# A change to a kernel

A Trainium2 kernel in raw Bass. Each change is traced through the code before it is run; then its result is given, and at the end why.

## The inputs

From the reference program:

~~~python
kernel_name = 'mk_hybrid_d1_jaxref_r8_9f1d19'
~~~

The reference program's inputs, by name, type and shape:

~~~text
L0_attn_a_x: float32 [4, 512, 256]
L0_attn_a_Wq: float32 [256, 256]
L0_attn_a_bq: float32 [256]
L0_attn_a_Wk: float32 [256, 256]
L0_attn_a_bk: float32 [256]
L0_attn_a_Wv: float32 [256, 256]
L0_attn_a_bv: float32 [256]
L0_attn_a_Wo: float32 [256, 256]
L0_attn_a_bo: float32 [256]
L0_attn_b_Wv: float32 [256, 256]
L0_attn_b_Wg: float32 [256, 256]
L0_attn_b_bg: float32 [256]
L0_attn_b_Wq: float32 [256, 256]
L0_attn_b_bq: float32 [256]
L0_attn_b_Wo: float32 [256, 256]
L0_ffn_W1: float32 [1024, 256]
L0_ffn_W2: float32 [256, 1024]
L0_ffn_W3: float32 [1024, 256]
~~~

## The kernel

This version passes the check below. Parts that the changes do not touch are left out, as marked.

~~~python
from contextlib import ExitStack
import concourse.bass as bass
from concourse import mybir
F32 = mybir.dt.float32
F32R = mybir.dt.float32r
ALU = mybir.AluOpType
ACT = mybir.ActivationFunctionType
AX = mybir.AxisListType
P = 128
BATCH, SEQ, D = 4, 512, 256
HEADS, HD = 16, 16
HID = 1024
TT = SEQ // P
KD = D // P
GROUPS = 4
GH = HEADS // GROUPS
# ... lines 17 to 23 stand in the diff
EPS = 1e-5
DECAY = 0.95
MSCALE = float((1.0 - DECAY) ** 0.5)
QI, KI = 0, 1
def build(nc, x, wq, wk, wv, wo, bqk_d, bv, bo, mv_, mg, mq, bgq_d, mo, w1, w2, w3, ident_d, had_d, out):
    ctx = ExitStack()
    with ctx:
        def sb(name, shape, dt=F32):
            return ctx.enter_context(nc.sbuf_tensor(name, shape, dt))
        def sem(name):
            return ctx.enter_context(nc.semaphore(name))
        X = sb("X", [P, BATCH * TT, D])
        XNs = sb("XNs", [P, TT, D])
        xf = sb("xf", [P, KD, SEQ])
        xTh = sb("xTh", [P, 2, KD, SEQ], F32R)
        xTl = sb("xTl", [P, 2, KD, SEQ], F32R)
        ring = sb("ring", [P, GROUPS, 2, GH, SEQ], F32R)
        PR = sb("PR", [P, 8, SEQ])
        Vp = sb("Vp", [P, TT, HEADS, 2 * HD])
        vst = sb("vst", [P, TT, D])
        qf = sb("qf", [P, 2, SEQ])
        qh = sb("qh", [P, 2, SEQ], F32R)
        ql = sb("ql", [P, 2, SEQ], F32R)
        OT = sb("OT", [P, SEQ // 32, 32])
        OTn = sb("OTn", [P, SEQ // 32, 32])
        AOf = sb("AOf", [P, SEQ])
        AOh = sb("AOh", [P, GROUPS, SEQ], F32R)
        AOl = sb("AOl", [P, GROUPS, SEQ], F32R)
        WAh = sb("WAh", [P, 3, KD, D], F32R)
        WAl = sb("WAl", [P, 3, KD, D], F32R)
        WOh = sb("WOh", [P, GROUPS, D], F32R)
        WOl = sb("WOl", [P, GROUPS, D], F32R)
        bqk = sb("bqk", [P, 4])
        bgq = sb("bgq", [P, 4])
        bvt = sb("bvt", [P, D])
        bot = sb("bot", [P, D])
        ident = sb("ident", [P, P])
        had = sb("had", [P, P])
# ... lines 62 to 73 left out
        credit = sb("credit", [P, 1])
        PS = ctx.enter_context(nc.psum_tensor("PS", [P, 8, SEQ], F32))
# ... lines 76 to 96 stand in the diff
            sem(n) for n in ("s1_ready", "max_done", "mh_done", "ml_done", "mt_ready", "mscr_out"))
        mrow_in = [sem(f"mrow_in{g}") for g in range(GROUPS)]
# ... lines 99 to 105 stand in the diff
            sem(n) for n in ("bg_ready", "bq_ready", "bv_ready", "bsg_done", "bsq_done", "bst2_done", "scan_done",
                             "load_done", "lh_done", "ll_done"))
        out_done = sem("out_done")
# ... lines 109 to 121 left out
        def _(sp):
            xv = x.rearrange("b (t p) d -> b p t d", p=P)
            sp.dma_start(X[:, 0:TT, :], xv[0, :, :, :]).then_inc(x_in[0], DMA)
            for i, w in enumerate((wq, wk)):
                sp.dma_start(qf[:, i, :].rearrange("p (k n) -> p k n", k=KD),
# ... lines 127 to 143 stand in the diff
                         .broadcast_to([MROW - QROWS, GROUPS * 2 * GH, SEQ])).then_inc(fill_in, DMA)
            sp.wait_ge(one_done, 1)
# ... lines 146 to 151 stand in the diff
                for part, t in ((0, qh), (1, ql)):
                    sp.dma_start(qscr[b, qk, part, mt, :, :, :].rearrange("r h n -> (r h) n"),
                                 t[:, n % 2, :].bitcast(F32)).then_inc(scr_out[n % 2], DMA)
            def ring_load(b, g):
                mt, h0 = g // 2, GH * (g % 2)
                for qk in (QI, KI):
                    sp.wait_ge(scr_out[qk], 2 * DMA * (2 * b + mt + 1))
                    for a in range(2):
                        dst = ring[32 * a:32 * a + 32, g, qk, :, :].rearrange("p h n -> p (h n)").bitcast(F32)
                        if qk == QI:
                            src = qscr[b, qk, a, mt, :, h0:h0 + GH, :].rearrange("r h n -> r (h n)")
                            src = src.unsqueeze(0).broadcast_to([2, HD, GH * SEQ])
                        else:
                            src = qscr[b, qk, :, mt, :, h0:h0 + GH, :].rearrange("a r h n -> a r (h n)")
                        sp.dma_start(dst, src).then_inc(ring_in[g], DMA)
            def max_rows(b, g):
                sp.wait_ge(mt_ready, 4 * b + g + 1)
                sp.dma_start(mscr[g, :, :, :].rearrange("k c n -> c k n"), mT[:, :]).then_inc(mscr_out, DMA)
                sp.wait_ge(mscr_out, DMA * (4 * b + g + 1))
                sp.dma_start(ring[MROW:MROW + 2, g, QI, :, :].rearrange("p h n -> p (h n)").bitcast(F32),
# ... lines 172 to 188 stand in the diff
            ring_load(0, 1)
            for n in range(2, 4):
                scratch_out(0, n)
# ... lines 192 to 205 stand in the diff
                if k == 1 and not first:
                    sp.wait_ge(st_ready, SLOTS * b)
                    ring_load(b, 3)
# ... lines 209 to 221 stand in the diff
            for c in range(BATCH):
                sp.wait_ge(x_done, 2 * (BATCH + 2 * BATCH + c + 1))
                sp.dma_start(ov[c, :, :, :], X[:, c * TT:(c + 1) * TT, :]).then_inc(out_done, DMA)
            sp.wait_ge(out_done, DMA * BATCH)
        @block.tensor
        def _(pe):
            def mm(dst, lhsT, rhs, start, stop):
                return nc.tensor.matmul(dst, lhsT, rhs, start=start, stop=stop, skip_group_check=True)
            def split_mm(dst, pairs, start=True, stop=True):
                n = 3 * len(pairs)
                ops = [(l, r) for ll, lh, rl, rh in pairs for l, r in ((ll, rh), (lh, rl), (lh, rh))]
                for i, (l, r) in enumerate(ops):
                    last = mm(dst, l, r, start and i == 0, stop and i == n - 1)
                return last
            def ln_transpose(L, dt, bank):
                for t in range(TT):
                    last = nc.tensor.transpose(bank[:, t * P:(t + 1) * P], XNs[:, t, dt * P:(dt + 1) * P], ident[:, :])
# ... lines 239 to 259 stand in the diff
            def out_projection(b, half, part):
                ops = [(t, g, a, w) for t in range(2) for g in range(GROUPS)
                       for a, w in ((AOl, WOh), (AOh, WOl), (AOh, WOh))]
                for i in range(6 * part, 6 * part + 6):
                    t, g, a, w = ops[i]
                    tok = (2 * half + t) * P
                    last = mm(MB[:, t * D:(t + 1) * D], a[:, g, tok:tok + P], w[:, g, :], i % 12 == 0, i % 12 == 11)
                if part == 3:
                    last.then_inc(wo_ready, 1)
# ... lines 269 to 279 left out
            def score_kq(b, k, first):
                g, i = k // 16, k % 16
                kt, j = i // GH, i % GH
# ... lines 283 to 288 left out
            def weigh_values(b, g, kt, first=False):
                s = 4 * b + g
                pe.wait_ge(exp_done, 16 * s + 4 * kt + 4)
                if kt == 0:
                    pe.wait_ge(vp_ready, s + 1)
                    if not first:
                        pe.wait_ge(ot_done, s)
                for j in range(GH):
# ... lines 297 to 326 stand in the diff
                g, i = k // 16, k % 16
                score_kq(b, k, first)
# ... lines 329 to 333 left out
                if i % 4 == 2:
                    if i > 2:
                        weigh_values(b, g, i // 4 - 1, first and g == 0)
                    elif g:
# ... lines 338 to 381 stand in the diff
                w3h, w3l = (v.rearrange("p (k n) -> p k n", k=KD) for v in parts(W_LIN))
                w2h, w2l = (v.rearrange("p (f n) -> p f n", f=FT) for v in parts(W_DOWN))
                def down(f):
                    pe.wait_ge(hl_done, FT * f0 + f + 1)
                    for t in range(TT):
                        ts = slice(t * P, (t + 1) * P)
# ... lines 388 to 392 left out
                pe.wait_ge(x_lo, 2 * (n + BATCH + 1))
                for f in range(FT):
                    fs = slice(f * P, (f + 1) * P)
                    pe.wait_ge(hf_done, FT * f0 + f + 1)
# ... lines 397 to 402 stand in the diff
                        pe.wait_ge(xns_ready, n + BATCH + 2)
                        ln_transpose(n + 1, 0, PS[:, 6, :])
                        ln_transpose(n + 1, 1, PS[:, 7, :])
                down(FT - 1)
            def mem_chunk(n, par):
# ... lines 408 to 410 left out
                for m in range(KD):
# ... lines 412 to 414 left out
                    for w, ready in ((1, bg_ready), (2, bq_ready), (0, bv_ready)):
                        split_mm(PS[:, 3 * m + w, :],
                                 [(wl[:, w, k, ms_], wh[:, w, k, ms_]) + xt(par, k) for k in range(KD)])\
                            .then_inc(ready, 1)
# ... lines 419 to 425 stand in the diff
                        ts = slice(t * P, (t + 1) * P)
                        last = split_mm(PS[:, 6 + t // 2, t % 2 * D:(t % 2 + 1) * D],
                                        [(AOl[:, m, ts], AOh[:, m, ts], wl[:, 3, m, :], wh[:, 3, m, :])],
# ... lines 429 to 442 stand in the diff
            for c in range(BATCH):
                ffn_chunk(2, 2 * BATCH + c, BATCH + c, c % 2, c == BATCH - 1)
        @block.scalar
# ... lines 446 to 517 stand in the diff
            windows(act, slot, tail)
            def ffn_chunk(n, f0, par, last):
                for f in range(FT):
                    act.wait_ge(g_ready, FT * f0 + f + 1)
                    nc.scalar.activation(PR[:, f % 2, :], PS[:, f % 2, :], ACT.Silu).then_inc(sg_done, 1)
                    act.wait_ge(hf_done, FT * f0 + f + 3)
# ... lines 524 to 530 stand in the diff
                    act.wait_ge(bg_ready, KD * c0 + m + 1)
                    nc.scalar.activation(PR[:, m, :], PS[:, 3 * m + 1, :], ACT.Sigmoid, bias=bgq[:, m:m + 1]).then_inc(bsg_done, 1)
                    act.wait_ge(bq_ready, KD * c0 + m + 1)
# ... lines 534 to 540 stand in the diff
                for cc in range(2):
                    ffn_chunk(2 * i + cc, 2 * i + cc, cc, False)
# ... lines 543 to 548 left out
        def _(dve):
            def pause():
                nc.vector.memset(spare[:, :], 0.0)
            def statistics(X0, n0, count, n):
                for t in range(count):
                    last = nc.vector.bn_stats(bst[:, n0 + t, :], X[:, X0 + t, :])
                last.then_inc(bst_done, 1)
                dve.wait_ge(bst_done, n)
                pause()
                for t in range(count):
                    last = nc.vector.bn_aggr(mom[:, n0 + t, :], bst[:, n0 + t, :])
                last.then_inc(mom_done, 1)
            def normalise(X0, n0, L, fresh=False):
                if not fresh:
                    dve.wait_ge(lnT_ready, 2 * L)
                for t in range(TT):
                    last = nc.vector.tensor_scalar(XNs[:, t, :], X[:, X0 + t, :], mom[:, bass.ds(n0 + t, 1), 0],
                                                   rstd[:, bass.ds(n0 + t, 1)], ALU.subtract, ALU.mult)
# ... lines 567 to 574 stand in the diff
            for i in range(3):
                dve.wait_ge(whi_done, i + 1)
                raw = xf[:, 0, :] if i == 2 else qf[:, i, :]
                lo(WAl[:, i, :, :].rearrange("p k n -> p (k n)"), raw, WAh[:, i, :, :].rearrange("p k n -> p (k n)"))\
# ... lines 579 to 590 stand in the diff
                src, dst = (PR[:, 4 * h:4 * h + 4, :].rearrange("p a n -> p (a n)")
                            .rearrange("p (m u r) -> p m u r", u=2, r=r * D) for h in (st % 2, 1 - st % 2))
                if st:
# ... lines 594 to 609 stand in the diff
                pair = kk // 2 % 2
                nc.vector.tensor_reduce(mxr[:, i - 1:i + 1], PS[:, 2 + 2 * pair:4 + 2 * pair, :], AX.X, ALU.max)\
                    .then_inc(max_done, 1)
# ... lines 613 to 628 left out
            def outputs(s, first=False):
# ... lines 630 to 635 left out
                                        rec[:, :].unsqueeze(2).broadcast_to([P, SEQ // 32, HD]), ALU.mult)\
                    .then_inc(otn_done, 1)
# ... lines 638 to 651 stand in the diff
                        if kk % 16 == 15:
                            transpose_max(4 * b + kk // 16)
                    elif not last:
                        row_max(b + 1, kk - SLOTS)
                        if kk % 16 == 15:
# ... lines 657 to 682 stand in the diff
                    nc.vector.tensor_tensor(PR[:, 2 + f % 2, :], PR[:, f % 2, :], PS[:, 2 + f % 2, :], ALU.mult)\
                        .then_inc(hf_done, 1)
                    dve.wait_ge(hh_done, FT * f0 + f + 1)
                    lo(AOl[:, f % 2, :], PR[:, 2 + f % 2, :], AOh[:, f % 2, :]).then_inc(hl_done, 1)
                    if f == 1 and not last:
                        dve.wait_ge(x_done, 2 * (n + BATCH))
                        pause()
                        prepare(n, X0)
# ... lines 691 to 696 stand in the diff
                    dve.wait_ge(y_ready, 2 * n + half + 1)
                    v = X[:, bass.ds(c4 + 2 * half, 2), :].rearrange("p t n -> p (t n)")
                    nc.vector.tensor_tensor(v, v, PS[:, bank + half, :], ALU.add).then_inc(x_done, 1)
            def mem_chunk(n, c4, X0):
# ... lines 701 to 704 left out
                for m in range(KD):
# ... lines 706 to 721 left out
                    lo(AOl[:, m, :], store, AOh[:, m, :]).then_inc(ll_done, 1)
                add_output(n, c4, 6)
            def following(i, cc):
# ... lines 725 to 731 stand in the diff
            for c in range(BATCH):
                ffn_chunk(2 * BATCH + c, BATCH + c, TT * c, TT * ((c + 1) % BATCH), c == BATCH - 1)
        @block.gpsimd
        def _(pool):
# ... lines 736 to 742 left out
            def lo(dst, src, h):
                return nc.gpsimd.tensor_tensor(dst, src, h.bitcast(F32), ALU.subtract)
            def x_lo_part(L, dt, par):
                pool.wait_ge(x_hi, 2 * L + dt + 1)
                lo(xTl[:, par, dt, :], xf[:, dt, :], xTh[:, par, dt, :]).then_inc(x_lo, 1)
            def qk_lo_part(b, n):
                pool.wait_ge(qk_hi, 4 * b + n + 1)
                lo(ql[:, n % 2, :], qf[:, n % 2, :], qh[:, n % 2, :]).then_inc(qk_lo, 1)
            def place_values(b, g, fresh=False):
                pool.wait_ge(v_copied, 2 * b + 2)
                if not fresh:
                    pool.wait_ge(av_done, 16 * b + 4 * g - 12)
                cs = slice(g * GH * HD, (g + 1) * GH * HD)
                nc.gpsimd.tensor_tensor(Vp[:, :, GH * g:GH * (g + 1), 0:HD],
                                        vst[:, :, cs].rearrange("p t (h c) -> p t h c", c=HD),
                                        bvt[:, cs].rearrange("p (h c) -> p h c", c=HD).unsqueeze(1)
                                        .broadcast_to([P, TT, GH, HD]), ALU.add).then_inc(vp_ready, 1)
# ... lines 760 to 762 left out
            def add_bo(b):
                v = X[:, bass.ds(TT * b, TT), :]
                nc.gpsimd.tensor_tensor(v, v, bot[:, :].unsqueeze(1).broadcast_to([P, TT, D]), ALU.add).then_inc(bo_added, 1)
            nc.gpsimd.memset(mhalf[:, :], -0.5)
            nc.gpsimd.memset(eps[:, :], EPS).then_inc(pool_init, 1)
            nc.gpsimd.memset(Vp[:, :, :, HD:HD + 1], 1.0).then_inc(pool_init, 1)
# ... lines 769 to 778 stand in the diff
            reciprocal_deviation(TT, (BATCH - 1) * TT, 2)
            add_bo(0)
            def slot(b, k, first, last):
# ... lines 782 to 785 left out
                if k == 18 and not last:
                    pool.wait_ge(xns_ready, b + 2)
# ... lines 788 to 802 stand in the diff
                reciprocal_deviation(0, TT, n + 4)
# ... lines 804 to 820 left out
    bqk = np.stack([a["attn_a_bq"][order].reshape(KD, P), a["attn_a_bk"][order].reshape(KD, P)], 1).reshape(2 * KD, P).T
    bgq = np.concatenate([a["attn_b_bg"].reshape(KD, P), a["attn_b_bq"].reshape(KD, P)]).T
    had = np.ones((1, 1), np.float32)
    while had.shape[0] < P:
        had = np.block([[had, had], [had, -had]])
# ... lines 826 to 839 left out
~~~

## The check

Each version is built for the chip and then run in the instruction-level simulator with its race detector on. The run must end, and the outputs must be finite and agree with the reference within bounds. A version can fail by a data race, a semaphore race, a deadlock, NaN or inf, wrong values, a read of memory that it has not written, or a refusal by the build. The simulator fills memory that was never written with NaN and refuses most reads of bytes that still belong to an earlier tile.

## Change 1, to the kernel above

~~~diff
--- before.py
+++ after.py
@@ -17,7 +17,12 @@
 FT = HID // P
 SLOTS = GROUPS * TT * GH
 AHEAD = 24
-TURN = 17
+TURN = 18
+OUT_PE, OUT_ADD = (8, 13), (12, 17)
+LN_PE = (20, 22)
+QK_PE, QK_OUT, RING_IN = (25, 29, 33, 37), (29, 33, 37, 41), (34, 38, 49)
+V_PE, V_PLACE = (41, 45), (48, 49, 57)
+SPLIT_AT = (31, 33, 35, 37, 42, 44, 46, 48, 57, 59, 61, 63)
 QROWS = 4 * HD
 MROW = 96
 DMA = 16
@@ -76,21 +81,25 @@
         OB, MB = PS[:, 6, :], PS[:, 7, :]
         qscr = nc.dram_tensor("qk_scratch", [BATCH, 2, 2, 2, HD, HEADS // 2, SEQ], F32, kind="Internal").ap()
         mscr = nc.dram_tensor("max_scratch", [GROUPS, 2 * GH * TT, P // 32, 32], F32, kind="Internal").ap()
-        wscr = nc.dram_tensor("weight_scratch", [4, P, 2, KD * HID], F32, kind="Internal").ap()
+        wscr = nc.dram_tensor("weight_scratch", [4, P, KD * HID], F32, kind="Internal").ap()
         W_UP, W_LIN, W_DOWN, W_MEM = range(4)
         def parts(slot):
             v = ring[:, slot, :, :, :].rearrange("p a h n -> p a (h n)")
             return v[:, 0, :], v[:, 1, :]
+        def quarter(slot, i):
+            return tuple(v[:, i * SEQ:(i + 1) * SEQ] for v in parts(slot))
         x_in = [sem(f"x_in{b}") for b in range(BATCH)]
-        wqk_in, wv_in, wo_in, bias_in, const_in = (sem(n) for n in ("wqk_in", "wv_in", "wo_in", "bias_in", "const_in"))
-        raw_in = [sem("raw_in0"), sem("raw_in1")]
-        zero_done, one_done, pool_init, fill_in, whi_done, wlo_done, had_ready, had_copied, fly_done, lhi_done, llo_done, wout = (
-            sem(n) for n in ("zero_done", "one_done", "pool_init", "fill_in", "whi_done", "wlo_done", "had_ready", "had_copied", "fly_done",
-                             "lhi_done", "llo_done", "wout"))
-        bst_done, mom_done, veps_done, rstd_done, xns_ready, lnT_ready, x_hi, x_lo = (
-            sem(n) for n in ("bst_done", "mom_done", "veps_done", "rstd_done", "xns_ready", "lnT_ready", "x_hi", "x_lo"))
-        qk_ready, qk_hi, qk_lo, v_ready, v_copied, vp_ready, bo_added = (
-            sem(n) for n in ("qk_ready", "qk_hi", "qk_lo", "v_ready", "v_copied", "vp_ready", "bo_added"))
+        wqk_in, wv_in, wo_in, bias_in, ident_in, const_in = (sem(n) for n in ("wqk_in", "wv_in", "wo_in", "bias_in",
+                                                                          "ident_in", "const_in"))
+        w2_in = sem("w2_in")
+        zero_done, one_done, pool_init, fill_in, whi_done, wlo_done, had_ready, had_copied, fly_done = (
+            sem(n) for n in ("zero_done", "one_done", "pool_init", "fill_in", "whi_done", "wlo_done", "had_ready",
+                             "had_copied", "fly_done"))
+        bst_done, mom_done, veps_done, rstd_done, xns_ready, lnT_ready, x_f, x_hi, x_lo = (
+            sem(n) for n in ("bst_done", "mom_done", "veps_done", "rstd_done", "xns_ready", "lnT_ready", "x_f", "x_hi",
+                             "x_lo"))
+        qk_ready, qk_f, qk_hi, qk_lo, v_ready, v_copied, vp_ready, bo_added = (
+            sem(n) for n in ("qk_ready", "qk_f", "qk_hi", "qk_lo", "v_ready", "v_copied", "vp_ready", "bo_added"))
         scr_out = [sem("scr_out0"), sem("scr_out1")]
         ring_in = [sem(f"ring_in{g}") for g in range(GROUPS)]
         s1_ready, max_done, mh_done, ml_done, mt_ready, mscr_out = (
@@ -99,7 +108,9 @@
         st_ready, exp_done, av_done, ot_done, rec_done, otn_done, aof_ready, aoh_done, aol_done, wo_ready, x_done = (
             sem(n) for n in ("st_ready", "exp_done", "av_done", "ot_done", "rec_done", "otn_done", "aof_ready",
                              "aoh_done", "aol_done", "wo_ready", "x_done"))
+        scr_w = [sem(f"scr_w{g}") for g in range(4)]
         w_in = [sem(f"w_in{g}") for g in range(4)]
+        lhi_done, llo_done, mem_hi, mem_lo = (sem(n) for n in ("lhi_done", "llo_done", "mem_hi", "mem_lo"))
         g_ready, u_ready, sg_done, hf_done, hh_done, hl_done, y_ready = (
             sem(n) for n in ("g_ready", "u_ready", "sg_done", "hf_done", "hh_done", "hl_done", "y_ready"))
         bg_ready, bq_ready, bv_ready, bsg_done, bsq_done, bst2_done, scan_done, load_done, lh_done, ll_done = (
@@ -127,17 +138,15 @@
                              w.rearrange("(k p) n -> p k n", p=P)).then_inc(wqk_in, DMA)
             sp.dma_start(xf[:, 0, :].rearrange("p (k n) -> p k n", k=KD),
                          wv.rearrange("(k p) n -> p k n", p=P)).then_inc(wv_in, DMA)
-            sp.dma_start(ident[:, :], ident_d).then_inc(const_in, DMA)
-            sp.dma_start(had[:, :], had_d).then_inc(const_in, DMA)
+            sp.dma_start(ident[:, :], ident_d).then_inc(ident_in, DMA)
+            sp.dma_start(bqk[:, :], bqk_d).then_inc(bias_in, DMA)
             sp.dma_start(PR[:, 0:4, :].rearrange("p a (u n) -> p (a u) n", n=D),
-                         w2.rearrange("(f p) n -> p f n", p=P)).then_inc(raw_in[0], DMA)
+                         w2.rearrange("(f p) n -> p f n", p=P)).then_inc(w2_in, DMA)
+            sp.dma_start(had[:, :], had_d).then_inc(w2_in, DMA)
             sp.dma_start(vst[:, :, :], wo.rearrange("g p n -> p g n")).then_inc(wo_in, DMA)
-            sp.dma_start(bqk[:, :], bqk_d).then_inc(bias_in, DMA)
-            sp.dma_start(bgq[:, :], bgq_d).then_inc(bias_in, DMA)
-            sp.dma_start(bvt[:, :], bv.partition_broadcast(P)).then_inc(bias_in, DMA)
-            sp.dma_start(bot[:, :], bo.partition_broadcast(P)).then_inc(bias_in, DMA)
-            for b in range(1, BATCH):
-                sp.dma_start(X[:, b * TT:(b + 1) * TT, :], xv[b, :, :, :]).then_inc(x_in[b], DMA)
+            sp.dma_start(bvt[:, :], bv.partition_broadcast(P)).then_inc(const_in, DMA)
+            sp.dma_start(bot[:, :], bo.partition_broadcast(P)).then_inc(const_in, DMA)
+            sp.dma_start(bgq[:, :], bgq_d).then_inc(const_in, DMA)
             sp.wait_ge(zero_done, 1)
             sp.dma_start(ring[QROWS:MROW, :, :, :, :].rearrange("p g a h n -> p (g a h) n").bitcast(F32),
                          OTn[0:MROW - QROWS, :, :].rearrange("p a c -> p (a c)").unsqueeze(1)
@@ -146,6 +155,8 @@
             for g in range(GROUPS):
                 sp.dma_start(ring[MROW:MROW + 2, g, KI, :, :].bitcast(F32),
                              AOf[0:2, :].unsqueeze(1).broadcast_to([2, GH, SEQ])).then_inc(fill_in, DMA)
+            for b in range(1, BATCH):
+                sp.dma_start(X[:, b * TT:(b + 1) * TT, :], xv[b, :, :, :]).then_inc(x_in[b], DMA)
             def scratch_out(b, n):
                 sp.wait_ge(qk_lo, 4 * b + n + 1)
                 mt, qk = n // 2, n % 2
@@ -172,17 +183,11 @@
                              mscr[g, :, :, :].rearrange("(a k) c n -> a (k c n)", a=2)).then_inc(mrow_in[g], DMA)
             def weights_in(w):
                 sp.wait_ge(st_ready, SLOTS * (BATCH - 1) + 16 * (w + 1))
-                sp.dma_start(ring[:, w, :, :, :].rearrange("p a h n -> p (a h n)").bitcast(F32),
-                             wscr[w, :, :, :].rearrange("p a n -> p (a n)")).then_inc(w_in[w], DMA)
-            def split_out(n, w):
-                sp.wait_ge(llo_done, n + 1)
-                for part, t in ((0, AOh), (1, AOl)):
-                    sp.dma_start(wscr[w, :, part, :], t[:, :, :].rearrange("p g n -> p (g n)").bitcast(F32))\
-                      .then_inc(wout, DMA)
-            def raw_load(half, j, k, src):
-                sp.dma_start(PR[:, 4 * half + j:4 * half + j + k, :].rearrange("p a n -> p (a n)")
-                             .rearrange("p (k n) -> p k n", k=KD),
-                             src.rearrange("(k p) n -> p k n", p=P)).then_inc(raw_in[half], DMA)
+                sp.wait_ge(scr_w[w], (4 if w == W_MEM else 1) * DMA)
+                sp.dma_start(parts(w)[1].bitcast(F32), wscr[w, :, :]).then_inc(w_in[w], DMA)
+            def layout(w, j, k, src):
+                sp.dma_start(wscr[w, :, j * SEQ:(j + k) * SEQ].rearrange("p (k n) -> p k n", k=KD),
+                             src.rearrange("(k p) n -> p k n", p=P)).then_inc(scr_w[w], DMA)
             for n in range(2):
                 scratch_out(0, n)
             ring_load(0, 0)
@@ -192,14 +197,11 @@
             ring_load(0, 2)
             ring_load(0, 3)
             sp.wait_ge(fly_done, 3)
-            raw_load(0, 0, 4, w1)
-            split_out(0, W_DOWN)
-            raw_load(1, 0, 4, w3)
-            split_out(1, W_UP)
-            for j, w in enumerate((mv_, mg, mq, mo)):
-                raw_load(0, j, 1, w)
-            split_out(2, W_LIN)
-            split_out(3, W_MEM)
+            sp.dma_start(wscr[W_DOWN, :, :], PR[:, 4:8, :].rearrange("p a n -> p (a n)")).then_inc(scr_w[W_DOWN], DMA)
+            layout(W_UP, 0, 4, w1)
+            layout(W_LIN, 0, 4, w3)
+            for j, src in enumerate((mv_, mg, mq, mo)):
+                layout(W_MEM, j, 1, src)
             max_rows(0, 0)
             def slot(b, k, first, last):
                 g, i = k // 16, k % 16
@@ -209,13 +211,13 @@
                 if i == 9 and not (last and g == 3):
                     max_rows(b + (g + 1) // GROUPS, (g + 1) % GROUPS)
                 if not last:
-                    if k in (27, 30, 33, 36):
-                        scratch_out(b + 1, (k - 27) // 3)
-                    if k in (33, 37, 49):
-                        g1 = (33, 37, 49).index(k)
+                    if k in QK_OUT:
+                        scratch_out(b + 1, QK_OUT.index(k))
+                    if k in RING_IN:
+                        g1 = RING_IN.index(k)
                         sp.wait_ge(st_ready, SLOTS * b + 16 * (g1 + 1))
                         ring_load(b + 1, g1)
-                elif k in (17, 33, 49):
+                elif k in (18, 33, 49):
                     weights_in(g - 1)
             windows(sp, slot, lambda b: weights_in(W_MEM))
             ov = out.rearrange("b (t p) d -> b p t d", p=P)
@@ -239,21 +241,21 @@
                 last.then_inc(lnT_ready, 1)
             def xt(par, kt):
                 return xTl[:, par, kt, :], xTh[:, par, kt, :]
-            def project_qk(b, n, part, fresh=False):
+            def project_qk(b, n, part, bank=MB):
                 w, m = n % 2, n // 2 * P
                 ops = [(lo, r, kt) for kt in range(KD) for lo, r in ((1, 1), (0, 0), (0, 1))]
                 for i in (2 * part, 2 * part + 1):
                     lo, r, kt = ops[i]
                     lhsT = (WAl if lo else WAh)[:, w, kt, m:m + P]
-                    last = mm(MB, lhsT, xt(0, kt)[r], i == 0, i == 5)
+                    last = mm(bank, lhsT, xt(0, kt)[r], i == 0, i == 5)
                 if part == 2:
                     last.then_inc(qk_ready, 1)
-            def project_v(b, half, part):
+            def project_v(b, half, part, bank=MB):
                 ops = [(t, kt, l, w) for t in range(2) for kt in range(KD) for l, w in ((0, WAh), (1, WAl), (1, WAh))]
                 for i in range(4 * part, 4 * part + 4):
                     t, kt, l, w = ops[i]
                     tok = (2 * half + t) * P
-                    last = mm(MB[:, t * D:(t + 1) * D], xt(0, kt)[l][:, tok:tok + P], w[:, 2, kt, :],
+                    last = mm(bank[:, t * D:(t + 1) * D], xt(0, kt)[l][:, tok:tok + P], w[:, 2, kt, :],
                               i % 6 == 0, i % 6 == 5)
                 if part == 2:
                     last.then_inc(v_ready, 1)
@@ -297,30 +299,26 @@
                     last = mm(OB[32 * j:32 * j + 32, :], Vp[:, kt, GH * g + j, :], PR[:, (4 * kt + j) % 8, :],
                               kt == 0, kt == TT - 1)
                 last.then_inc(av_done, 1)
-            pe.wait_ge(const_in, 2 * DMA)
-            pe.wait_ge(raw_in[0], DMA)
-            for n in range(FT // 2):
-                last = mm(PS[:, 2 + n, :], had[:, :], PR[:, n, :], True, True)
-            last.then_inc(had_ready, 1)
+            pe.wait_ge(ident_in, DMA)
             pe.wait_ge(xns_ready, 1)
-            ln_transpose(0, 0, MB)
-            pe.wait_ge(x_hi, 1)
-            ln_transpose(0, 1, MB)
+            for dt in range(KD):
+                ln_transpose(0, dt, PS[:, dt, :])
             pe.wait_ge(wlo_done, 3)
             pe.wait_ge(x_lo, 2)
             for n in range(4):
-                if n:
-                    pe.wait_ge(qk_hi, n)
                 for part in range(3):
-                    project_qk(0, n, part)
-            pe.wait_ge(qk_hi, 4)
-            for part in range(3):
-                project_v(0, 0, part)
-            pe.wait_ge(v_copied, 1)
-            for part in range(3):
-                project_v(0, 1, part)
-            pe.wait_ge(fill_in, 5 * DMA)
+                    project_qk(0, n, part, PS[:, 2 + n, :])
+            pe.wait_ge(w2_in, 2 * DMA)
+            pe.wait_ge(qk_f, 2)
+            for n in range(FT // 2):
+                last = mm(PS[:, n, :], had[:, :], PR[:, n, :], True, True)
+            last.then_inc(had_ready, 1)
+            for half in range(2):
+                for part in range(3):
+                    project_v(0, half, part, PS[:, 6 + half, :])
+            pe.wait_ge(fill_in, (1 + GROUPS) * DMA)
             pe.wait_ge(had_copied, 1)
+            pe.wait_ge(v_copied, 2)
             for kk in range(AHEAD):
                 score_qk(0, kk, True)
             def slot(b, k, first, last):
@@ -338,44 +336,49 @@
                         weigh_values(b, g - 1, TT - 1)
                     elif not first:
                         weigh_values(b - 1, GROUPS - 1, TT - 1)
-                if not first and 8 <= k < 16:
-                    if k == 8:
+                if not first and (OUT_PE[0] <= k < OUT_PE[0] + 4 or OUT_PE[1] <= k < OUT_PE[1] + 4):
+                    if k == OUT_PE[0]:
                         pe.wait_ge(aol_done, 4 * b + 1)
                         pe.wait_ge(v_copied, 2 * b + 2)
-                    if k == 12:
+                    half = int(k >= OUT_PE[1])
+                    if k == OUT_PE[1]:
                         pe.wait_ge(x_done, 2 * b - 1)
-                    out_projection(b - 1, (k - 8) // 4, (k - 8) % 4)
-                if k == (24 if last else 18):
+                    out_projection(b - 1, half, k - OUT_PE[half])
+                if k == LN_PE[0] + 6 * last:
                     pe.wait_ge(xns_ready, b + 2)
                     ln_transpose(b + 1, 0, MB)
-                if k == (26 if last else 20):
-                    pe.wait_ge(x_hi, 2 * b + 3)
+                if k == LN_PE[1] + 6 * last:
+                    pe.wait_ge(x_f, 2 * b + 3)
                     ln_transpose(b + 1, 1, MB)
                 if not last:
-                    if 22 <= k < 34:
-                        n, part = (k - 22) // 3, (k - 22) % 3
-                        if k == 22:
-                            pe.wait_ge(x_hi, 2 * b + 4)
+                    for n, k0 in enumerate(QK_PE):
+                        if k == k0 and n == 0:
                             pe.wait_ge(x_lo, 2 * b + 4)
-                        elif part == 0:
-                            pe.wait_ge(qk_hi, 4 * b + 4 + n)
-                        project_qk(b + 1, n, part)
-                    if 35 <= k < 41:
-                        half, part = (k - 35) // 3, (k - 35) % 3
-                        if k == 35:
-                            pe.wait_ge(qk_hi, 4 * b + 8)
-                        if k == 38:
+                        elif k == k0:
+                            pe.wait_ge(qk_f, 4 * b + 4 + n)
+                        if k0 <= k < k0 + 3:
+                            project_qk(b + 1, n, k - k0)
+                    for half, k0 in enumerate(V_PE):
+                        if k == k0 and half == 0:
+                            pe.wait_ge(qk_f, 4 * b + 8)
+                        elif k == k0:
                             pe.wait_ge(v_copied, 2 * b + 3)
-                        project_v(b + 1, half, part)
+                        if k0 <= k < k0 + 3:
+                            project_v(b + 1, half, k - k0)
             def tail(b):
                 weigh_values(b - 1, GROUPS - 1, TT - 1)
-                pe.wait_ge(aol_done, 4 * b + 1)
-                pe.wait_ge(x_hi, 2 * b + 2)
-                for half in range(2):
-                    if half:
-                        pe.wait_ge(x_done, 2 * b - 1)
-                    for part in range(4):
-                        out_projection(b - 1, half, part)
+                pe.wait_ge(x_f, 2 * b + 2)
+                pe.wait_ge(max_done, 8 * GROUPS * b)
+                for g in range(GROUPS):
+                    if g in (0, GROUPS - 1):
+                        pe.wait_ge(aol_done, 4 * b + (g > 0))
+                    for t in range(TT):
+                        ts = slice(t * P, (t + 1) * P)
+                        last = split_mm(PS[:, (7, 5)[t // 2], t % 2 * D:(t % 2 + 1) * D],
+                                        [(AOl[:, g, ts], AOh[:, g, ts], WOl[:, g, :], WOh[:, g, :])],
+                                        g == 0 and t % 2 == 0, g == GROUPS - 1)
+                        if g == GROUPS - 1 and t % 2:
+                            last.then_inc(wo_ready, 1)
             windows(pe, slot, tail)
             def ffn_chunk(p, n, f0, par, last):
                 w1h, w1l = (v.rearrange("p (k n) -> p k n", k=KD) for v in parts(W_UP))
@@ -397,6 +400,8 @@
                     for bank, wl, wh, ready in ((f % 2, w1l, w1h, g_ready), (2 + f % 2, w3l, w3h, u_ready)):
                         split_mm(PS[:, bank, :], [(wl[:, k, fs], wh[:, k, fs]) + xt(par, k) for k in range(KD)])\
                             .then_inc(ready, 1)
+                    if f == 1:
+                        pe.wait_ge(x_done, 2 * (n + BATCH))
                     if f:
                         down(f - 1)
                     if f == 4 and not last:
@@ -419,7 +424,7 @@
                 pe.wait_ge(xns_ready, n + BATCH + 2)
                 for dt in range(KD):
                     ln_transpose(n + 1, dt, PS[:, 6 + dt, :])
-                pe.wait_ge(x_hi, 2 * (n + BATCH + 2))
+                pe.wait_ge(x_f, 2 * (n + BATCH + 2))
                 for m in range(KD):
                     pe.wait_ge(ll_done, KD * c0 + m + 1)
                     for t in range(TT):
@@ -429,14 +434,11 @@
                                         m == 0 and t % 2 == 0, m == KD - 1)
                         if m == KD - 1 and t % 2:
                             last.then_inc(y_ready, 1)
-            for w in (W_UP, W_LIN, W_DOWN):
-                pe.wait_ge(w_in[w], DMA)
+            pe.wait_ge(llo_done, 3 * 4)
             with pe.Fori(0, 2) as i:
                 for cc in range(2):
-                    if cc == 0:
-                        pe.wait_ge(x_done, 2 * BATCH)
                     ffn_chunk(0, 2 * i + cc, 2 * i + cc, cc, False)
-            pe.wait_ge(w_in[W_MEM], DMA)
+            pe.wait_ge(mem_lo, 4)
             with pe.Fori(0, 2) as i:
                 for cc in range(2):
                     mem_chunk(BATCH + 2 * i + cc, cc)
@@ -446,72 +448,84 @@
         def _(act):
             def hi(dst, src, scale=1.0):
                 return nc.scalar.activation(dst, src, ACT.Copy, scale=scale)
-            def ln_evacuate(L, dt, par, bank, fresh=False):
+            def ln_evacuate(L, dt, bank, fresh=False):
                 act.wait_ge(lnT_ready, 2 * L + dt + 1)
                 if not fresh:
                     act.wait_ge(x_lo, 2 * L - 1 + dt)
-                hi(xf[:, dt, :], bank)
-                hi(xTh[:, par, dt, :], bank).then_inc(x_hi, 1)
-            def qk_evacuate(b, n, fresh=False):
+                hi(xf[:, dt, :], bank).then_inc(x_f, 1)
+            def ln_hi(L, dt, par):
+                act.wait_ge(x_f, 2 * L + dt + 1)
+                hi(xTh[:, par, dt, :], xf[:, dt, :]).then_inc(x_hi, 1)
+            def qk_evacuate(b, n, bank=MB, fresh=False):
                 act.wait_ge(qk_ready, 4 * b + n + 1)
-                if not (fresh and n < 2):
+                if not fresh:
+                    act.wait_ge(qk_lo, 4 * b + n - 1)
+                nc.scalar.activation(qf[:, n % 2, :], bank, ACT.Identity, bias=bqk[:, n:n + 1]).then_inc(qk_f, 1)
+            def qk_split(b, n, fresh=False):
+                act.wait_ge(qk_f, 4 * b + n + 1)
+                if not fresh:
                     act.wait_ge(scr_out[n % 2], 2 * DMA * (2 * b + n // 2))
-                nc.scalar.activation(qf[:, n % 2, :], MB, ACT.Identity, bias=bqk[:, n:n + 1])
-                nc.scalar.activation(qh[:, n % 2, :], MB, ACT.Identity, bias=bqk[:, n:n + 1]).then_inc(qk_hi, 1)
-            def v_evacuate(b, half, fresh=False):
+                hi(qh[:, n % 2, :], qf[:, n % 2, :]).then_inc(qk_hi, 1)
+            def v_evacuate(b, half, bank=MB, fresh=False):
                 act.wait_ge(v_ready, 2 * b + half + 1)
                 if not fresh:
                     act.wait_ge(vp_ready, 4 * b)
-                hi(vst[:, 2 * half:2 * half + 2, :].rearrange("p t n -> p (t n)"), MB).then_inc(v_copied, 1)
+                hi(vst[:, 2 * half:2 * half + 2, :].rearrange("p t n -> p (t n)"), bank).then_inc(v_copied, 1)
             act.wait_ge(wqk_in, 2 * DMA)
             for i in range(2):
                 hi(WAh[:, i, :, :].rearrange("p k n -> p (k n)"), qf[:, i, :]).then_inc(whi_done, 1)
             act.wait_ge(wv_in, DMA)
             hi(WAh[:, 2, :, :].rearrange("p k n -> p (k n)"), xf[:, 0, :]).then_inc(whi_done, 1)
+            act.wait_ge(wlo_done, 3)
+            for dt in range(KD):
+                ln_evacuate(0, dt, PS[:, dt, :], True)
+                ln_hi(0, dt, 0)
+            act.wait_ge(bias_in, DMA)
+            for n in range(4):
+                qk_evacuate(0, n, PS[:, 2 + n, :], n < 2)
+                qk_split(0, n, n < 2)
             act.wait_ge(wo_in, DMA)
             hi(WOh[:, :, :].rearrange("p g n -> p (g n)"), vst[:, :, :].rearrange("p t n -> p (t n)")).then_inc(whi_done, 1)
             act.wait_ge(had_ready, 1)
             for n in range(FT // 2):
-                last = hi(PR[:, n, :], PS[:, 2 + n, :])
+                last = hi(PR[:, n, :], PS[:, n, :], 1.0 / HID ** 0.5)
             last.then_inc(had_copied, 1)
-            act.wait_ge(wlo_done, 3)
-            for dt in range(KD):
-                ln_evacuate(0, dt, 0, MB, True)
-            act.wait_ge(bias_in, 4 * DMA)
-            for n in range(4):
-                qk_evacuate(0, n, True)
             act.wait_ge(wlo_done, 4)
             for half in range(2):
-                v_evacuate(0, half, True)
-            def split_hi(n, half, ready, count, scale=1.0):
-                act.wait_ge(ready, count)
-                if n:
-                    act.wait_ge(wout, 2 * DMA * n)
-                hi(AOh[:, :, :].rearrange("p g n -> p (g n)"),
-                   PR[:, 4 * half:4 * half + 4, :].rearrange("p a n -> p (a n)"), scale).then_inc(lhi_done, 1)
-            split_hi(0, 1, fly_done, 3, 1.0 / HID ** 0.5)
-            split_hi(1, 0, raw_in[0], 2 * DMA)
-            split_hi(2, 1, raw_in[1], DMA)
-            split_hi(3, 0, raw_in[0], 6 * DMA)
-            act.wait_ge(llo_done, 4)
+                v_evacuate(0, half, PS[:, 6 + half, :], True)
+            act.wait_ge(fly_done, 3)
+            def w_hi(w, i):
+                if i == 0:
+                    act.wait_ge(w_in[w], DMA)
+                h, raw = quarter(w, i)
+                hi(h, raw.bitcast(F32)).then_inc(lhi_done, 1)
             def slot(b, k, first, last):
                 g, i = k // 16, k % 16
                 act.wait_ge(st_ready, SLOTS * b + k + 1)
                 if k % 4 == 0 and not (first and k < 8):
                     act.wait_ge(av_done, 16 * b + k // 4 - 1)
+                if k == 4 and first:
+                    act.wait_ge(scr_w[W_DOWN], DMA)
                 nc.scalar.activation(PR[:, k % 8, :], PS[:, k % 2, :], ACT.Exp, scale=HD ** -0.5).then_inc(exp_done, 1)
-                if k == TURN - 1 and first:
-                    act.wait_ge(wout, 8 * DMA)
                 if i == 6 and not (first and g == 0):
                     act.wait_ge(aof_ready, 4 * b + g)
                     hi(AOh[:, (g - 1) % GROUPS, :], AOf[:, :]).then_inc(aoh_done, 1)
-                if k in ((25, 27) if last else (19, 21)):
-                    ln_evacuate(b + 1, 0 if k in (19, 25) else 1, 0, MB)
+                for dt in range(KD):
+                    if k == LN_PE[dt] + 6 * last:
+                        ln_evacuate(b + 1, dt, MB)
+                    if k == LN_PE[dt] + 6 * last + 1:
+                        ln_hi(b + 1, dt, 0)
                 if not last:
-                    if k in (25, 28, 31, 34):
-                        qk_evacuate(b + 1, (k - 25) // 3)
-                    if k in (38, 41):
-                        v_evacuate(b + 1, (k - 38) // 3)
+                    for n, k0 in enumerate(QK_PE):
+                        if k == k0 + 2:
+                            qk_evacuate(b + 1, n)
+                        if k == k0 + 3:
+                            qk_split(b + 1, n)
+                    if k - 2 in V_PE:
+                        v_evacuate(b + 1, V_PE.index(k - 2))
+                elif k in SPLIT_AT:
+                    n = SPLIT_AT.index(k)
+                    w_hi(n // 4, n % 4)
             def tail(b):
                 act.wait_ge(aof_ready, 4 * b)
                 hi(AOh[:, GROUPS - 1, :], AOf[:, :]).then_inc(aoh_done, 1)
@@ -524,7 +538,8 @@
                     hi(AOh[:, f % 2, :], PR[:, 2 + f % 2, :]).then_inc(hh_done, 1)
                     if f == 5 and not last:
                         for dt in range(KD):
-                            ln_evacuate(n + BATCH + 1, dt, 1 - par, PS[:, 6 + dt, :])
+                            ln_evacuate(n + BATCH + 1, dt, PS[:, 6 + dt, :])
+                            ln_hi(n + BATCH + 1, dt, 1 - par)
             def mem_chunk(n, par):
                 c0 = n - BATCH
                 for m in range(KD):
@@ -534,7 +549,8 @@
                     nc.scalar.activation(PR[:, 2 + m, :], PS[:, 3 * m + 2, :], ACT.Sigmoid, bias=bgq[:, 2 + m:3 + m]).then_inc(bsq_done, 1)
                     if m:
                         for dt in range(KD):
-                            ln_evacuate(n + BATCH + 1, dt, 1 - par, PS[:, 6 + dt, :])
+                            ln_evacuate(n + BATCH + 1, dt, PS[:, 6 + dt, :])
+                            ln_hi(n + BATCH + 1, dt, 1 - par)
                     act.wait_ge(load_done, KD * c0 + m + 1)
                     hi(AOh[:, m, :], PR[:, 4 + m, :]).then_inc(lh_done, 1)
             with act.Fori(0, 2) as i:
@@ -567,8 +583,8 @@
                 last.then_inc(xns_ready, 1)
             def lo(dst, src, h):
                 return nc.vector.tensor_tensor(dst, src, h.bitcast(F32), ALU.subtract)
+            nc.vector.memset(AOf[:, :], 1.0).then_inc(one_done, 1)
             nc.vector.memset(OTn[:, :, :], 0.0).then_inc(zero_done, 1)
-            nc.vector.memset(AOf[:, :], 1.0).then_inc(one_done, 1)
             nc.vector.memset(decay[:, :], DECAY)
             dve.wait_ge(x_in[0], DMA)
             statistics(0, 0, TT, 1)
@@ -579,12 +595,15 @@
                     .then_inc(wlo_done, 1)
             dve.wait_ge(rstd_done, 1)
             normalise(0, 0, 0, True)
+            for dt in range(KD):
+                dve.wait_ge(x_hi, dt + 1)
+                lo(xTl[:, 0, dt, :], xf[:, dt, :], xTh[:, 0, dt, :]).then_inc(x_lo, 1)
+            for n in range(4):
+                dve.wait_ge(qk_hi, n + 1)
+                lo(ql[:, n % 2, :], qf[:, n % 2, :], qh[:, n % 2, :]).then_inc(qk_lo, 1)
             dve.wait_ge(whi_done, 4)
             lo(WOl[:, :, :].rearrange("p g n -> p (g n)"), vst[:, :, :].rearrange("p t n -> p (t n)"),
                WOh[:, :, :].rearrange("p g n -> p (g n)")).then_inc(wlo_done, 1)
-            for b in range(1, BATCH):
-                dve.wait_ge(x_in[b], DMA)
-            statistics(TT, TT, (BATCH - 1) * TT, 2)
             dve.wait_ge(had_copied, 1)
             for st in range(3):
                 r = 1 << st
@@ -594,16 +613,9 @@
                     dve.wait_ge(fly_done, st)
                 nc.vector.tensor_tensor(dst[:, :, 0, :], src[:, :, 0, :], src[:, :, 1, :], ALU.add)
                 nc.vector.tensor_tensor(dst[:, :, 1, :], src[:, :, 0, :], src[:, :, 1, :], ALU.subtract).then_inc(fly_done, 1)
-            for n, half in enumerate((1, 0, 1, 0)):
-                dve.wait_ge(lhi_done, n + 1)
-                raw = PR[:, 4 * half:4 * half + 4, :].rearrange("p a n -> p (a n)")
-                h = AOh[:, :, :].rearrange("p g n -> p (g n)")
-                dst = AOl[:, :, :].rearrange("p g n -> p (g n)")
-                if n:
-                    lo(dst, raw, h).then_inc(llo_done, 1)
-                else:
-                    nc.vector.scalar_tensor_tensor(dst, raw, 1.0 / HID ** 0.5, h.bitcast(F32), ALU.mult, ALU.subtract)\
-                        .then_inc(llo_done, 1)
+            for b in range(1, BATCH):
+                dve.wait_ge(x_in[b], DMA)
+            statistics(TT, TT, (BATCH - 1) * TT, 2)
             def row_max(b, kk):
                 g, i = kk // 16, kk % 16
                 dve.wait_ge(s1_ready, 32 * b + kk // 2 + 1)
@@ -638,14 +650,16 @@
                 dve.wait_ge(otn_done, s)
                 dve.wait_ge(aol_done, s)
                 nc.vector.transpose(AOf[:, :], OTn[:, :, :].rearrange("p a c -> p (a c)")).then_inc(aof_ready, 1)
-            def add_attention(b, half):
+            def add_attention(b, half, bank=MB):
                 dve.wait_ge(wo_ready, 2 * b + half + 1)
                 dve.wait_ge(bo_added, b + 1)
                 v = X[:, bass.ds(TT * b + 2 * half, 2), :].rearrange("p t n -> p (t n)")
-                nc.vector.tensor_tensor(v, v, MB, ALU.add).then_inc(x_done, 1)
+                nc.vector.tensor_tensor(v, v, bank, ALU.add).then_inc(x_done, 1)
             def slot(b, k, first, last):
                 g, i = k // 16, k % 16
                 kk = k + AHEAD
+                if k in OUT_ADD and not first:
+                    add_attention(b - 1, OUT_ADD.index(k))
                 if k % 2:
                     if kk < SLOTS:
                         row_max(b, kk)
@@ -657,26 +671,24 @@
                             transpose_max(4 * b + kk // 16)
                 if i == 4 and not (first and g == 0):
                     outputs(4 * b + g)
-                if k in (12, 16) and not first:
-                    add_attention(b - 1, (k - 12) // 4)
-                if k == 17:
+                if k == 18:
                     if last:
                         dve.wait_ge(x_done, 2 * b)
                         statistics(0, 0, TT, 3)
                     else:
                         normalise(TT * (b + 1), TT * (b + 1), b + 1)
-                if k == 22 and last:
+                if k == 23 and last:
                     dve.wait_ge(rstd_done, 3)
                     normalise(0, 0, BATCH)
             def tail(b):
                 outputs(4 * b)
                 for half in range(2):
-                    add_attention(b - 1, half)
+                    add_attention(b - 1, half, PS[:, (7, 5)[half], :])
             dve.wait_ge(rstd_done, 2)
             windows(dve, slot, tail)
             def prepare(n, X0):
                 statistics(X0, 0, TT, n + 4)
-            def ffn_chunk(n, f0, c4, X0, last):
+            def ffn_chunk(n, f0, c4, X0, last, split_mem=False):
                 for f in range(FT):
                     dve.wait_ge(u_ready, FT * f0 + f + 1)
                     dve.wait_ge(sg_done, FT * f0 + f + 1)
@@ -691,6 +703,13 @@
                     if f == 3 and not last:
                         dve.wait_ge(rstd_done, n + 4)
                         normalise(X0, 0, n + BATCH + 1)
+                    if split_mem and f == 5:
+                        dve.wait_ge(w_in[W_MEM], DMA)
+                        h, raw = (v[:, bass.ds(n * SEQ, SEQ)] for v in parts(W_MEM))
+                        nc.vector.tensor_copy(h, raw.bitcast(F32)).then_inc(mem_hi, 1)
+                    if split_mem and f == 6:
+                        dve.wait_ge(mem_hi, n + 1)
+                        lo(raw, raw.bitcast(F32), h).then_inc(mem_lo, 1)
                 add_output(n, c4, 4)
             def add_output(n, c4, bank):
                 for half in range(2):
@@ -725,7 +744,7 @@
                 return TT * (2 * i + 1) if cc == 0 else 2 * TT * (1 - i)
             with dve.Fori(0, 2) as i:
                 for cc in range(2):
-                    ffn_chunk(2 * i + cc, 2 * i + cc, TT * (2 * i + cc), following(i, cc), False)
+                    ffn_chunk(2 * i + cc, 2 * i + cc, TT * (2 * i + cc), following(i, cc), False, True)
             with dve.Fori(0, 2) as i:
                 for cc in range(2):
                     mem_chunk(BATCH + 2 * i + cc, TT * (2 * i + cc), following(i, cc))
@@ -769,10 +788,7 @@
             nc.gpsimd.memset(Vp[:, :, :, HD + 1:], 0.0).then_inc(hf_done, 2)
             pool.wait_ge(pool_init, 2)
             reciprocal_deviation(0, TT, 1)
-            for dt in range(KD):
-                x_lo_part(0, dt, 0)
-            for n in range(4):
-                qk_lo_part(0, n)
+            pool.wait_ge(const_in, 3 * DMA)
             for g in range(GROUPS):
                 place_values(0, g, True)
             pool.wait_ge(xns_ready, 1)
@@ -788,15 +804,21 @@
                     add_bo(b + 1)
                 if k == 18 and last:
                     reciprocal_deviation(0, TT, 3)
-                if k in ((26, 28) if last else (20, 22)):
-                    x_lo_part(b + 1, 0 if k in (20, 26) else 1, 0)
+                for dt in range(KD):
+                    if k == LN_PE[dt] + 6 * last + 1:
+                        x_lo_part(b + 1, dt, 0)
                 if k in (24, 40, 56):
                     output_lo(4 * b + k // 16, k // 16 - 1)
                 if not last:
-                    if k in (27, 29, 32, 35):
-                        qk_lo_part(b + 1, (27, 29, 32, 35).index(k))
-                    if k in (42, 43, 57):
-                        place_values(b + 1, (42, 43, 57).index(k))
+                    if k - 3 in QK_PE:
+                        qk_lo_part(b + 1, QK_PE.index(k - 3))
+                    if k in V_PLACE:
+                        place_values(b + 1, V_PLACE.index(k))
+                elif k in SPLIT_AT:
+                    n = SPLIT_AT.index(k)
+                    pool.wait_ge(lhi_done, n + 1)
+                    h, raw = quarter(n // 4, n % 4)
+                    lo(raw, raw.bitcast(F32), h).then_inc(llo_done, 1)
             nc.gpsimd.memset(credit[:, :], 0.0).then_inc(aol_done, 1)
             windows(pool, slot, lambda b: output_lo(4 * b, GROUPS - 1))
             def prepare(n, par):
~~~

### Trace

1. Hunks in order.
- Constants: `TURN = 18` and the slot tables.
- `wscr` loses its part axis; `quarter` is new; semaphores are split (`ident_in`, `w2_in`, `x_f`, `qk_f`, `scr_w`, `mem_hi`, `mem_lo`).
- SP prologue: constants regrouped, X batches 1 to 3 loaded later. Weights go DRAM to DRAM, except W_DOWN from PR[4:8].
- SP slots use QK_OUT and RING_IN; `weights_in` fills only part 1 of a ring slot.
- PE: prologue spread over banks 0 to 7, new slot times, tail accumulating in banks 7 and 5, ffn `x_done` wait moved to f == 1.
- ACT: evacuation and rounding separated, `w_hi` quarters in place.
- DVE: prologue lows, `add_attention` moved, W_MEM split inside the ffn.
- Pool: prologue lows gone, in-place lows at SPLIT_AT.

2. Do regrouped input semaphores still cover their readers? PE waits `ident_in` 16 before the transposes, and `w2_in` 32 for both w2 and had. ACT waits `bias_in` 16, now only bqk. Pool waits `const_in` 48 before bvt and bot. bgq has no direct wait on ACT; its first use is in the mem chunk, downstream of `vp_ready`, which Pool raises after `const_in` 48. All are full counts, as the Trainium skill's DMA page requires.

3. Prologue banks. Transposes write banks 0 and 1, q/k projections banks 2 to 5. The Hadamard product then writes banks 0 to 3: can it meet ACT still reading? `pe.wait_ge(qk_f, 2)` means banks 2 and 3 are read, and ACT's two `x_f` copies precede those. ACT may still read banks 4 and 5, which are different banks, so the PSUM page's collision rule is not touched. Values go to banks 6 and 7. Scores start after `had_copied` 1, which follows the reads of banks 4 and 5 and 0 to 3, and after `v_copied` 2. Closed.

4. Prologue cycle? ACT `qk_split(0, 2)` waits `scr_out[0]` 32, from `scratch_out(0, 0)`, which needs `qk_lo` 1, from DVE after `qk_hi` 1. DVE reaches that after `x_hi` 2. SP's earlier waits need only DVE memsets, first in its queue. The qf guard: n = 2 waits `qk_lo` 1, the low of n = 0 in the same buffer; n = 3 waits 2. No cycle.

5. wq, wk and wv sit in qf and xf. ACT's `act.wait_ge(wlo_done, 3)` stands before the first overwrite. vst holds wo until `wlo_done` 4, awaited before `v_evacuate`. DVE raises 4 without needing `had_copied`, so no loop forms.

6. Hadamard data: copies write PR[0:4] after `had_ready`, scaled once; stages go 0:4 to 4:8, back, and to 4:8 again. SP stores PR[4:8] after `fly_done` 3. Exp k = 0 to 3 writes PR[0:4] after ACT's `fly_done` 3; k = 4 waits `scr_w[W_DOWN]` 16, so the store has finished. Total scale remains 1/sqrt(1024), and the old scaling in both split halves is gone. Right value.

7. Weight DMAs: w1 gives [128, 2, 1024] into 2048 words; each memory weight gives [128, 2, 256], 512 words, four of them. `weights_in` waits 64 for W_MEM and 16 for the others. Ring slot 0 is loaded at SP k = 18 after `st_ready` 208, that is slot 15 of b = 3. Slots 1 and 2 wait 224 and 240. W_MEM waits 256. Old K readers are finished.

8. Splits: ACT k = 31 waits `w_in[0]`, writes the Q half from the K half, and raises `lhi_done` 1. Pool waits 1 and subtracts in place. k = 42 uses w = 1, k = 57 w = 2, k = 63 makes 12. PE waits `llo_done` 12. The Q half's readers, max-row DMA included, precede the finished scores. SBUF operands and same-shape subtraction are legal on Pool.

9. W_MEM: DVE chunks n = 0 to 3 copy words n*512 onward at f == 5, raise `mem_hi` n+1, wait for it at f == 6, and subtract. Names h and raw survive between those trips of f. After chunk 3 `mem_lo` is 4, what PE awaits. No quarter is skipped or done twice. A register offset followed by bitcast keeps four-byte elements, so alignment holds.

10. MB in the middle window, b = 1: out projection at 8 to 11, add at 12; 13 to 16 after `x_done` 1, add at 17. DVE normalises at 18, so `xns_ready` 3 implies both adds. Transpose at 20; at 22 PE waits `x_f` 5. At 25 it waits `x_lo` 6. At 29 it waits `qk_f` 9, batch 2's n = 0, raised at ACT 27. At 41 it waits 12, at 45 `v_copied` 5. Closed by counts.

11. Could the moved adds stall DVE and PE together? DVE at 17 needs PE slot 16, whose S1 tile is kk = 40; DVE's slot 15 has already reduced kk = 39. PE 13 needs the add at 12, which needs only PE 11. Both are satisfiable.

12. SP middle trip: outs at 29, 33, 37, 41 follow Pool's lows at 28, 32, 36, 40. Load g = 0 at 34 needs n = 0, 1. Load g = 1 at 38 has n = 2 DMAs in flight on the same semaphore; could they fill the wait? `qk_split` n = 2 already waited for the full prior count, so the earlier data has landed. Load g = 2 at 49 follows n = 3. S1 for the next batch begins at k = 40, after 34.

13. Values: V evacuates at 43 and 47, Pool places at 48, 49, 57; g = 2 needs `av_done` 16b+12, met at PE slot 50. The fourth placement is in left-out lines. xTh writes need `x_f`, hence `lnT_ready`, issued by PE after older matmuls; the Trainium skill says matmuls complete in program order.

14. Last window: add at 17 gives `x_done` 6, statistics at 18, normalise at 23, transposes at 26 and 28 with `x_f` 9. The window loop itself is left out; no printed action with `not first` lies at or above 18, and no `last` action below it.

15. Tail, b = 4: PE waits `x_f` 10 (bank 7 free) and `max_done` 128 (bank 5 free, 32 per batch). `aol_done` 16 covers the credit plus fifteen outputs, so groups 0 to 2; 17 covers group 3. In each bank only the first matmul of the even t starts; the odd half finds bits cleared and overwrites, then all groups add. This is the PSUM page's first idiom with disjoint columns. DVE reads bank 7, then 5.

16. The `x_done` 8 wait removed before the ffn: what did it guard? f = 0 writes banks 0 and 2, both already read. Bank 5 is first written by down(0) at f == 1, behind the new `x_done` 2(n+4). For n = 8 that is 24 = 8+8+8, reachable. AOh[:, 0] is rewritten only after ffn matmuls, which complete after PE's tail reads.

17. Weighing: every traced count and bank closes. The riskiest new access is the tail's accumulation in bank 5 beside DVE's maxima, then down(0) overwriting it; `pe.wait_ge(max_done, 8 * GROUPS * b)` and the f == 1 `x_done` wait close both sides. What remains is the unprinted window loop and the dynamic bitcast slice. The forecast is a pass.

Verdict before the run: it passes the check (chance of passing: 83 in 100).

### Result

The version passed the check.

## Why change 1 passed

A near version failed with a semaphore race:

~~~text
SemaphoreRace: PE (I-323) waits for semaphore $108 const_in >= 16, which can be met by SP (I-56) (incremented it to 16) and also by SP (I-63) (incremented it to 64): on hardware the wait may pass after either.
~~~

From that version to this one:

~~~diff
--- before.py
+++ after.py
@@ -90,5 +90,6 @@
             return tuple(v[:, i * SEQ:(i + 1) * SEQ] for v in parts(slot))
         x_in = [sem(f"x_in{b}") for b in range(BATCH)]
-        wqk_in, wv_in, wo_in, bias_in, const_in = (sem(n) for n in ("wqk_in", "wv_in", "wo_in", "bias_in", "const_in"))
+        wqk_in, wv_in, wo_in, bias_in, ident_in, const_in = (sem(n) for n in ("wqk_in", "wv_in", "wo_in", "bias_in",
+                                                                          "ident_in", "const_in"))
         w2_in = sem("w2_in")
         zero_done, one_done, pool_init, fill_in, whi_done, wlo_done, had_ready, had_copied, fly_done = (
@@ -138,5 +139,5 @@
             sp.dma_start(xf[:, 0, :].rearrange("p (k n) -> p k n", k=KD),
                          wv.rearrange("(k p) n -> p k n", p=P)).then_inc(wv_in, DMA)
-            sp.dma_start(ident[:, :], ident_d).then_inc(const_in, DMA)
+            sp.dma_start(ident[:, :], ident_d).then_inc(ident_in, DMA)
             sp.dma_start(bqk[:, :], bqk_d).then_inc(bias_in, DMA)
             sp.dma_start(PR[:, 0:4, :].rearrange("p a (u n) -> p (a u) n", n=D),
@@ -299,5 +300,5 @@
                               kt == 0, kt == TT - 1)
                 last.then_inc(av_done, 1)
-            pe.wait_ge(const_in, DMA)
+            pe.wait_ge(ident_in, DMA)
             pe.wait_ge(xns_ready, 1)
             for dt in range(KD):
@@ -788,5 +789,5 @@
             pool.wait_ge(pool_init, 2)
             reciprocal_deviation(0, TT, 1)
-            pool.wait_ge(const_in, 4 * DMA)
+            pool.wait_ge(const_in, 3 * DMA)
             for g in range(GROUPS):
                 place_values(0, g, True)
~~~

`ident`'s load could most easily have broken. It shares the SP queue with later constant loads, but PE needs it early, before the first transposes. The line that keeps it right is `sp.dma_start(ident[:, :], ident_d).then_inc(ident_in, DMA)`, read by `pe.wait_ge(ident_in, DMA)`: one DMA, one full count of 16.

In the near version the same load raised `const_in`, as did the `bvt`, `bot` and `bgq` loads. Those are four DMAs, 64 in all, yet PE waited only for 16. The message names PE (I-323), SP (I-56), which brought `const_in` to 16, and SP (I-63), which brought it to 64. Counting the printed DMAs from `ident`, these are likely the `ident` and `bgq` loads.

Nothing made SP hold the later three back until PE had passed or until the `ident` load had landed. The DMA page states the rule: engines finish independently, so increments of several DMAs in flight on one semaphore can fill an intermediate count before the first has landed. PE could then transpose with a partly loaded `ident` (not run on a chip).

Pool's `const_in` wait was the full total in both versions, 64 there and 48 here. `w2_in` also has two DMAs, but its reader waits for both, 32.

The trace in hindsight. The forecast was right. Step 2 decided it: `ident_in` 16, `w2_in` 32 and `const_in` 48 each equal the total of their DMAs. Step 8 is false in "the Q half's readers, max-row DMA included": the max-row DMA writes `ring[MROW:MROW + 2, g, QI, ...]`, so it is a writer. The order that step claims still holds, since the scores need those rows. The counts 208, 224, 240 and 256, the tail's 128, 16 and 17, and `x_done` 24 recount correctly. Steps 13 and 14 lean on the unprinted fourth placement and window loop, and step 16 on the unprinted body of `down`. The result settles the doubts over the window loop and the dynamic bitcast slice for build and simulator only.

To carry over. When a change regroups input DMAs over semaphores, add up all increments that can be in flight on each one and check that every wait asks for that total, unless the increments it leaves out are ordered after the wait or after the increments it counts. A load needed earlier than its group is covered by its own semaphore or by a wait for the group's total, or by a wait for its own count if the rest of the group is ordered after that wait or after its increments.
